# A change to a kernel

A Trainium2 kernel in raw Bass. Each change is traced through the code before it is run; then its result is given, and at the end why.

## The inputs

From the reference program:

~~~python
kernel_name = 'mk_decoder_preln_d1_seqx_r4_23ee3c'
~~~

The reference program's inputs, by name, type and shape:

~~~text
x: float32 [4, 512, 512]
ctx_512: float32 [4, 512, 128]
L0_attn_weight_qkv: float32 [3072, 512]
L0_attn_weight_proj: float32 [512, 2048]
L0_ffn_gate_w: float32 [8, 512]
L0_ffn_w1: float32 [8, 352, 512]
L0_ffn_w2: float32 [8, 352, 512]
L0_ffn_w3: float32 [8, 512, 352]
L0_ffn_sw1: float32 [704, 512]
L0_ffn_sw2: float32 [704, 512]
L0_ffn_sw3: float32 [512, 704]
~~~

## The kernel

This version passes the check below. Parts that the changes do not touch are left out, as marked.

~~~python
from collections import namedtuple
from contextlib import ExitStack
import concourse.bass as bass
from concourse import mybir
P = 128
ALU = mybir.AluOpType
ACT = mybir.ActivationFunctionType
AX_X = mybir.AxisListType.X
F32 = mybir.dt.float32
F32R = mybir.dt.float32r
BF16 = mybir.dt.bfloat16
BATCH, SEQ, HID = 4, 512, 512
TOK_TILES = SEQ // P
TILES = BATCH * TOK_TILES
KC = HID // P
# ... lines 16 to 20 left out
ATT_SCALE = float(D) ** -0.5
# ... lines 22 to 35 left out
class Count:
    def __init__(self, sem, start=0):
        self.sem, self.start, self.n = sem, start, 0
    def mark(self, ins):
        ins.then_inc(self.sem, 1)
        self.n += 1
        return self.start + self.n
    def seal(self, eng, ins):
        eng.wait_ge(self.sem, self.mark(ins))
# ... lines 45 to 130 left out
def turned(pe, dst, src, ident):
    return pe.matmul(dst, src, ident, start=True, stop=True, is_transpose=True)
# ... lines 133 to 138 left out
def gather_moments(eng, count, st, first, n, s_var):
# ... lines 140 to 145 left out
    eng.tensor_scalar(st["ve"][:, tiles], st["mv"][:, tiles, 1], EPS, None, ALU.add).then_inc(s_var, 1)
def roots(eng, count, st, first, n, s_pow, pow_value):
# ... lines 148 to 152 left out
    count.seal(eng, eng.tensor_scalar(nt, nt, -0.5, 1.5, ALU.mult, ALU.add))
    count.seal(eng, eng.tensor_tensor(rstd, rstd, nt, ALU.mult))
KV, XG, XD = 8, 4, 16
# ... lines 156 to 161 left out
VW = 32
# ... lines 163 to 175 left out
             (END + 1, 1): [("x", 0)], (END + 1, 3): [("x_low", 0), ("g", 0)]}
def cross_steps(m):
    ops = []
    for k in range(8):
        at = S_FIRST + S_UNITS * m + 2 * k
        units = [("s", n) for n in (at, at + 1) if n < S_UNITS * ITEMS]
        ops += units[0:1]
        if m < ITEMS:
            ops += [("st", 2 * k + 1), ("st", 2 * k)]
        ops += units[1:]
        if m == 0 and k in ITEM_OUTS:
            ops.append(("out", ITEM_OUTS[k]))
        ops += [("t",) + turn for turn in turns_in(m, k)]
        if 1 <= m <= ITEMS and k % 2:
            ops.append(("pv", k // 2))
        ops += [("f",) + op for op in EARLY_FFN.get((m, k), [])]
        ops.append(("end", k))
    return ops
X_TURNS = FIRST_TURNS + [op[1:] for item in range(ITEMS + 2) for op in cross_steps(item) if op[0] == "t"]
def taken(kind, n):
    return sum(what != "o" for what, _ in X_TURNS[:X_TURNS.index((kind, n)) + 1])
def score_of(u):
    return u // 8 * 2 + u % 2, u % 8 // 2
def block_of(n):
    return n // 8 * 2 + n % 2, n // 2 % TOK_TILES, n ^ 1
# ... lines 201 to 206 stand in the diff
ROWS_PAD = N_PAIR * PAIR
KINDS = EXPERTS + 1
PARTS = 3 * KINDS
TOP = 2
N_ROUTED = (TOP * BATCH * SEQ - EXPERTS) // P + EXPERTS
N_SMALL = EXPERTS + 1
N_BIG = (N_ROUTED - N_SMALL) // 2
assert 2 * N_BIG + N_SMALL == N_ROUTED
N_SLOT = N_BIG + N_SMALL
BIG = 2 * P
SORTED = N_ROUTED * P
THRESHOLDS = BATCH * SEQ // BIG
WC = 3
ROWS_LAST = WIDE - 2 * P
TAIL_TILES = 5
HEAD_TILES = TILES - TAIL_TILES
N_Y = HEAD_TILES + N_ROUTED + TAIL_TILES
RING = 3
Y_RING = 4
SMALL_AT = [(2 * i + 1) * N_SLOT // (2 * N_SMALL) for i in range(N_SMALL)]
BIG_AT = [s for s in range(N_SLOT) if s not in SMALL_AT]
COLUMN = {s: n for n, s in enumerate(BIG_AT + SMALL_AT)}
Step = namedtuple("Step", "x load y opens closes")
def ffn_steps():
    steps = [Step(t, n, t, n == 0, n == 1) for n in range(2) for t in range(2)]
# ... lines 232 to 258 left out
def logits_in(i):
    return range(*LOGITS_FROM[i:i + 2]) if i + 1 < len(LOGITS_FROM) else range(0)
# ... lines 261 to 263 left out
for step_n in range(N_FFN):
    TURNS += [("x", x) for x in turns_of(step_n)] + [("g", t) for t in logits_in(step_n)]
LAST_LOGITS = max(i for i in range(N_FFN) if len(logits_in(i)))
PICK_STEP = LAST_LOGITS + 1
RANK_STEP = PICK_STEP + 2
def mixed_tile(n):
    return n // 4 * 2 + n % 2, n // 2 % 2
def mixed_before(i):
    plan = {4: 4, 5: 8, 6: 13, 7: 18, 8: 23, 9: 28}
    return plan.get(i - TAIL_AT, 0) if i < N_FFN else TOP * TILES
def build(nc, x, ctx_in, w_qkv_t, w_proj_t, gate_t, w1_t, w2_t, w3_t, kinds, out):
    x_v = x.rearrange("b (t p) c -> b p t c", p=P)
    ctx_v = ctx_in.rearrange("b (t p) c -> b p t c", p=P)
    w1_v = w1_t.rearrange("(c p) n -> p c n", p=P)
    w2_v = w2_t.rearrange("(c p) n -> p c n", p=P)
    gate_v = gate_t.rearrange("(c p) e -> p c e", p=P)
    out_v = out.rearrange("b (t p) c -> b p t c", p=P)
    w_v = w_qkv_t.rearrange("(c p) (g n) -> g p c n", p=P, g=GROUPS)
    wo_v = w_proj_t.rearrange("(g h p) n -> g p h n", p=P, g=GROUPS)
    with ExitStack() as whole:
        def sem(name):
            return whole.enter_context(nc.semaphore(name))
        def keep(name, shape, dt=F32):
            return whole.enter_context(nc.sbuf_tensor(name, shape, dt))
        ps = whole.enter_context(nc.psum_tensor("ps", [P, 8, 512], F32))
        res = keep("res", [P, TILES, HID])
        ident = keep("ident", [P, P])
        norm = {n: keep(n, [P, TILES] + w) for n, w in (("stats", [6]), ("mv", [2]), ("ve", []), ("rstd", []),
# ... lines 292 to 297 stand in the diff
        s_dve = sem("s_dve")
        s_var = sem("s_var")
        s_pow = sem("s_pow")
        s_xn = sem("s_xn")
        s_xt = sem("s_xt")
        s_xh = sem("s_xh")
        s_xl = sem("s_xl")
        s_out = sem("s_out")
        s_wp = [sem(f"s_wp{n}") for n in range(NPROJ)]
        s_wo = sem("s_wo")
        s_wh = sem("s_wh")
        s_wl = sem("s_wl")
        s_s = sem("s_s")
        s_max = sem("s_max")
        s_exp = sem("s_exp")
        s_pn = sem("s_pn")
        s_t = sem("s_t")
        s_te = sem("s_te")
        s_pv = sem("s_pv")
        s_ah = sem("s_ah")
        s_al = sem("s_al")
        s_g = sem("s_g")
        s_q = sem("s_q")
        s_ql = sem("s_ql")
        s_tl = sem("s_tl")
        s_res = sem("s_res")
        S_BANK, T_BANK, O_BANK, G_BANK = 0, 2, 4, 6
# ... lines 325 to 335 left out
        s_xkl = sem("s_xkl")
        s_xks = sem("s_xks")
        s_xk3 = [sem(f"s_xk3{n}") for n in range(2)]
        s_xqh = sem("s_xqh")
        s_xql = sem("s_xql")
        s_xqs = sem("s_xqs")
        s_xq3 = [sem(f"s_xq3{n}") for n in range(4)]
        s_xmax = sem("s_xmax")
        s_mh = sem("s_mh")
        s_ml = sem("s_ml")
        s_ms = sem("s_ms")
        s_m3 = [sem(f"s_m3{n}") for n in range(2)]
        s_vx = sem("s_vx")
        s_od = sem("s_od")
        s_to = sem("s_to")
        s_xs = sem("s_xs")
        s_st = sem("s_st")
        s_xe = sem("s_xe")
        s_xpv = sem("s_xpv")
        s_oe = sem("s_oe")
        s_gw = sem("s_gw")
        s_fn = sem("s_fn")
        s_gt = sem("s_gt")
        s_gh = sem("s_gh")
        s_ft = sem("s_ft")
# ... lines 361 to 366 stand in the diff
        s_blank = sem("s_blank")
        s_num = sem("s_num")
        s_pick = sem("s_pick")
        s_rank = sem("s_rank")
        s_place = sem("s_place")
        s_tab = sem("s_tab")
        s_sort = sem("s_sort")
        s_xr = [sem(f"s_xr{n}") for n in range(4)]
        s_wd = [[sem(f"s_w{k}{n}") for n in range(RING)] for k in (1, 2, 3)]
        s_a1, s_a2, s_a3 = (sem(f"s_a{n}") for n in (1, 2, 3))
        s_b1, s_b2, s_b3 = (sem(f"s_b{n}") for n in (1, 2, 3))
        s_h1 = sem("s_h1")
        s_h2 = sem("s_h2")
        s_si = sem("s_si")
        s_hd = sem("s_hd")
        s_ht = sem("s_ht")
        s_hh = sem("s_hh")
        s_hl = sem("s_hl")
        s_y = sem("s_y")
        s_ya = sem("s_ya")
        s_yd = sem("s_yd")
        s_ys = [sem(f"s_ys{n}") for n in range(Y_RING)]
        s_back = [sem(f"s_back{n}") for n in range(8)]
        s_mix = sem("s_mix")
        H1, H2, HT, HY, TURN, LOGIT, RANK = 0, 1, 2, 6, 3, 5, 5
        XST, XS, XO, XT = 0, 3, 6, 7
# ... lines 393 to 399 left out
        xh = sba("xh", [P, KC, BATCH * SEQ], F32R)
        with ExitStack() as come:
            staged = come.enter_context(nc.sbuf_tensor("staged", [P, KC, BATCH * SEQ], F32))
        xl = sba("xl", [P, KC, BATCH * SEQ], F32R)
        wh = sba("wh", [P, KC, NPROJ * P], F32R)
        woh = sba("woh", [P, QPG, HID], F32R)
        with ExitStack() as come:
            w_raw = come.enter_context(nc.sbuf_tensor("w_raw", [P, KC, NPROJ * P], F32))
            wo_raw = come.enter_context(nc.sbuf_tensor("wo_raw", [P, QPG, HID], F32))
        wl = sba("wl", [P, KC, NPROJ * P], F32R)
# ... lines 410 to 455 left out
        def sbc(name, shape, dt=F32):
            return pc.enter_context(nc.sbuf_tensor(name, shape, dt))
        def block_of_weights(n):
            w12h, w3h = sbc(f"w12h{n}", [P, KC, 2, WIDE], F32R), sbc(f"w3h{n}", [P, WC, HID], F32R)
            with ExitStack() as come:
                w12_raw = come.enter_context(nc.sbuf_tensor(f"w12_raw{n}", [P, KC, 2, WIDE], F32))
                w3_raw = come.enter_context(nc.sbuf_tensor(f"w3_raw{n}", [P, WC, HID], F32))
            w12l, w3l = sbc(f"w12l{n}", [P, KC, 2, WIDE], F32R), sbc(f"w3l{n}", [P, WC, HID], F32R)
# ... lines 464 to 468 left out
        x_h = sbc("x_h", [P, 2, KC, P], F32R)
        x_l = sbc("x_l", [P, 2, KC, P], F32R)
        xg = sbc("xg", [P, 2, KC, P])
# ... lines 472 to 483 left out
        share = sbc("share", [P, TOP, TILES])
        pick = sbc("pick", [P, TOP, TILES, EXPERTS])
        chosen = sbc("chosen", [P, TILES, EXPERTS], BF16)
        place_f = sbc("place_f", [P, TOP, TILES])
        place = sbc("place", [P, TOP, TILES], mybir.dt.int32)
        total = sbc("total", [P, EXPERTS])
        counts_e = sbc("counts_e", [P, 2, EXPERTS])
        ends = sbc("ends", [P, 2, EXPERTS])
        begins = sbc("begins", [P, 2, EXPERTS])
        limit = sbc("limit", [P, EXPERTS])
        shift = sbc("shift", [P, EXPERTS])
        grid = sbc("grid", [P, 2, EXPERTS, EXPERTS])
        grid_s = sbc("grid_s", [P, N_SLOT, EXPERTS])
        grid_b = sbc("grid_b", [P, N_SMALL, EXPERTS])
        slot_f = sbc("slot_f", [P, N_SLOT])
        back_f = sbc("back_f", [P, N_SMALL])
        free_f = sbc("free_f", [P, N_SMALL])
        slot_i = sbc("slot_i", [P, N_SLOT], mybir.dt.int32)
        num_i = sbc("num_i", [P, N_BIG], mybir.dt.int32)
        number = sbc("number", [P, N_SLOT])
        back = sbc("back", [P, N_SMALL])
        rev = sbc("rev", [P, EXPERTS])
        full = sbc("full", [P, 2, THRESHOLDS])
        upto = sbc("upto", [P, EXPERTS, EXPERTS])
        before_t = sbc("before_t", [P, P], BF16)
# ... lines 509 to 519 stand in the diff
        k_way = nc.dram_tensor("k_way", (2, X_PART, KV, SEQ), F32).ap()
        q_way = nc.dram_tensor("q_way", (2, X_PART, 2 * XG, SEQ), F32).ap()
        m_way = nc.dram_tensor("m_way", (2, 2, 2, 2, SEQ), F32).ap()
        block = whole.enter_context(nc.Block())
        @block.sync
        def _(sp):
            for b in range(BATCH):
                sp.dma_start(res[:, b * TOK_TILES:(b + 1) * TOK_TILES, :], x_v[b]).then_inc(s_x[b], 16)
                if b == 0:
                    for n in range(NPROJ):
                        sp.dma_start(w_raw[:, :, columns(n)], w_v[0][:, :, columns(n)]).then_inc(s_wp[n], 16)
            sp.dma_start(wo_raw[:, :, :], wo_v[0]).then_inc(s_wo, 16)
            for g in range(GROUPS - 1):
                for n in range(NPROJ):
                    sp.wait_ge(s_g, chains_done(g, last_use(n)))
                    sp.dma_start(w_raw[:, :, columns(n)], w_v[g + 1][:, :, columns(n)]).then_inc(s_wp[n], 16)
                sp.wait_ge(s_g, chains_done(g + 1, TOK_TILES))
                sp.dma_start(wo_raw[:, :, :], wo_v[g + 1]).then_inc(s_wo, 16)
            sp.wait_ge(s_q, N_QKV * GROUPS)
            def context(b):
                if b:
                    sp.wait_ge(s_cp, b)
                    sp.wait_ge(s_vx, b)
                sp.dma_start(ctx_s[:, :, :], ctx_v[b]).then_inc(s_ctx, 16)
            def to_rows(way, hi, lo, s_hi, s_lo, value, s_kept):
# ... lines 545 to 603 left out
            def load_piece(which, load):
# ... lines 605 to 610 left out
                if load >= RING:
                    last = LOAD_LAST[load - RING]
                    if which < 2:
                        sp.wait_ge((s_h1, s_h2)[which], last + 1)
                    else:
                        sp.wait_ge(s_y, last + 1)
                if which < 2:
                    sp.dma_start(w12_raw[buf][:, :, which, :], (w1_v, w2_v)[which][:, :, bass.ds(block * WIDE, WIDE)])\
                        .then_inc(s_wd[which][buf], 16)
                else:
                    sp.dma_start(w3_raw[buf][:, :, :], w3_t[bass.ds(block * WIDE, WC * P), :]
                                 .rearrange("(i p) n -> p i n", p=P)).then_inc(s_wd[which][buf], 16)
# ... lines 623 to 637 left out
            for m in range(ITEMS):
# ... lines 639 to 656 left out
                if m == END - 4:
                    sp.dma_start(gate_s[:, :, :], gate_v).then_inc(s_gw, 16)
# ... lines 659 to 663 left out
            for which in range(3):
                load_piece(which, 1)
# ... lines 666 to 670 left out
            for which in range(3):
                load_piece(which, 2)
# ... lines 673 to 698 left out
        def _(pool):
            pool.memset(ident[:, :], 0.0).then_inc(s_cst, 1)
# ... lines 701 to 704 left out
            pool.affine_select(out=ident[:, :], in_=ident[:, :], compare_op=ALU.not_equal, fill=1.0, base=0,
# ... lines 706 to 746 left out
            def build_values(b):
# ... lines 748 to 752 left out
                for kv in range(KV):
                    ins = pool.tensor_tensor(vx[:, b % 2, kv, :, 0:XD], ctx_h[:, kv],
                                             one.unsqueeze(2).to_broadcast(shape), ALU.mult)
                ins.then_inc(s_vx, 1)
# ... lines 757 to 766 left out
            def add_result(n):
# ... lines 768 to 770 left out
                pool.tensor_tensor(dst, xo[:, n % 2].rearrange("p (t h) d -> p t (h d)", t=TOK_TILES), dst, ALU.add)\
# ... lines 772 to 824 left out
            pool.tensor_scalar(rev[:, :], numbers, -1.0, float(EXPERTS), ALU.mult, ALU.add).then_inc(s_num, 1)
            pool.tensor_scalar(back[:, :], number[:, 0:N_SMALL], -1.0, float(N_SMALL - 1), ALU.mult, ALU.add)\
                .then_inc(s_num, 1)
            for k in range(2):
                pool.tensor_scalar(full[:, k, :], number[:, 0:THRESHOLDS], float(BIG), float(k * P), ALU.mult, ALU.add)\
# ... lines 830 to 847 left out
        def _(pe):
            pe.wait_ge(s_cst, 6)
            def turn_tile(t):
# ... lines 851 to 853 left out
                for c in range(KC):
                    last = turned(pe, ps[:, S_BANK + t % 4, c * P:(c + 1) * P],
                                  staged[:, c, t * P:(t + 1) * P], ident[:, :])
# ... lines 857 to 859 left out
            def project(piece, b, bank, low_of=None):
                toks = slice(b * SEQ, (b + 1) * SEQ)
                parts = [(w[:, c, columns(piece)], xx[:, c, toks]) for w, xx in ((wh, xh), (wl, xh), (wh, xl))
                         for c in range(KC)]
                for n, (lhs, rhs) in enumerate(parts):
                    if low_of is not None and n == 2 * KC:
                        pe.wait_ge(s_xl, low_of)
                    ins = pe.matmul(ps[:, G_BANK + bank, :], lhs, rhs, start=(n == 0), stop=(n == len(parts) - 1))
                ins.then_inc(s_g, 1)
            def turn_v(bank):
                for t in range(TOK_TILES):
                    last = turned(pe, ps[:, T_BANK + bank, t * P:(t + 1) * P], v_t[:, t * P:(t + 1) * P], ident[:, :])
# ... lines 872 to 907 left out
            def turn_up(kind, n):
                if kind == "k":
                    pe.wait_ge(s_cp, n + 1)
                    for i in range(TOK_TILES):
                        ins = turned(pe, ps[:, XT, i * P:(i + 1) * P],
                                     ctx_p[:, i, :], ident[:, :])
                elif kind == "q":
                    pe.wait_ge(s_xn2, TOK_TILES * (n // (KV // 2) + 1))
                    at = n % (KV // 2) * P
                    for i in range(TOK_TILES):
                        ins = turned(pe, ps[:, XT, i * P:(i + 1) * P],
                                     xn[:, i, at:at + P], ident[:, :])
                else:
                    pe.wait_ge(s_ml, n + 1)
                    ins = turned(pe, ps[0:32, XT, 0:P], xm[:, n % 2].rearrange("p s l h -> p (s l h)"), ident[:, :])
                ins.then_inc({"k": s_kt, "q": s_qt, "m": s_mt}[kind], 1)
# ... lines 924 to 949 left out
            def group(g, place):
                for op, c, t, k in walk(place):
# ... lines 952 to 968 left out
                    elif op[0] == "turn":
                        pe.wait_ge(s_pn, N_UNIT * g + op[1] + 1)
                        pe.wait_ge(s_tl, turns_done(g, t) - 1)
                        for j in range(op[1] % TOK_TILES + 1):
                            ins = turned(pe, ps[:, T_BANK + (1 + t) % 2, j * P:(j + 1) * P],
                                               probs[op[1] % 4][:, j * P:(j + 1) * P], ident[:, :])
                        ins.then_inc(s_t, 1)
                    elif op[0] == "pv":
                        b, h = op[1] // QPG, op[1] % QPG
                        pe.wait_ge(s_tl, turns_done(g, t))
                        for j in reversed(range(TOK_TILES)):
                            for v, p in ((vh, pth), (vl, pth), (vh, ptl)):
                                pv = pe.matmul(ps[:, O_BANK + h % 2, j * P:], v[:, b % 2, j, :],
                                                p[:, 4 * j:3 * j + TOK_TILES, :].rearrange("p i n -> p (i n)"),
                                                start=(j == TOK_TILES - 1 and (v, p) == (vh, pth)), stop=True,
                                                skip_group_check=True)
# ... lines 985 to 999 left out
                    elif op[0] == "xt":
                        pe.wait_ge(s_xn, op[1] + 1)
                        chain_taken(g, place, c)
                        for j in range(KC):
                            ins = turned(pe, ps[:, G_BANK + c % 2, j * P:(j + 1) * P],
                                         staged[:, j, op[1] * P:(op[1] + 1) * P], ident[:, :])
                        ins.then_inc(s_g, 1)
# ... lines 1007 to 1022 left out
            def cross(m):
                for op in cross_steps(m):
                    if op[0] == "t":
# ... lines 1026 to 1033 left out
                        else:
                            pe.wait_ge(s_oe, n + 1)
                            for i in range(TOK_TILES):
                                ins = turned(pe, ps[:, XT, i * P:(i + 1) * P], o_t[:, n % 2, i * P:(i + 1) * P],
                                             ident[:, :])
                            ins.then_inc(s_ot, 1)
# ... lines 1040 to 1060 left out
                    elif op[0] == "pv":
# ... lines 1062 to 1069 left out
                        for h in range(XG):
                            ins = pe.matmul(ps[VW * h:VW * (h + 1), XO, :], vx[:, n // KV % 2, n % KV, j, :],
                                            xp[n % 2][:, h, j, :], start=(j == 0), stop=(j == TOK_TILES - 1),
                                            tile_position=(0, VW * h))
                        if j == TOK_TILES - 1:
                            ins.then_inc(s_xpv, 1)
            def bank_of_turn(kind, n):
                at = TURNS.index((kind, n))
                if at == 0:
                    pe.wait_ge(s_xmax, S_UNITS * ITEMS)
                if at >= 2:
                    before, m = TURNS[at - 2]
                    pe.wait_ge(s_gh if before == "g" else s_fl, m + 1)
                return TURN + at % 2
            def turn_row(bank, src):
                for c in range(KC):
                    ins = turned(pe, ps[:, bank, c * P:(c + 1) * P], src[:, c * P:(c + 1) * P], ident[:, :])
                return ins
            def turn_for_logits(t):
                pe.wait_ge(s_fn, t + 1)
                turn_row(bank_of_turn("g", t), fn_all[:, t, :]).then_inc(s_gt, 1)
            def turn_x(n):
                bank = bank_of_turn("x", n)
                if routed(n) is not None:
                    q = routed(n)
                    pe.wait_ge(s_xr[q % 4], 16 * (q // 4) + 16)
                    src = mixed[:, q % 4, :]
                elif n < HEAD_TILES:
                    pe.wait_ge(s_fn, n + 1)
                    src = fn_all[:, n, :]
                else:
# ... lines 1101 to 1114 stand in the diff
                pe.matmul(rank_ps[:, 0:EXPERTS * TILES], before_t[:, :], every, start=True, stop=True)
                for n in range(1, TILES + 1):
                    ins = pe.matmul(rank_ps[:, EXPERTS * n:], ones_b[:, :], every[:, 0:EXPERTS * (TILES + 1 - n)],
                                    start=False, stop=True, skip_group_check=True)
                ins.then_inc(s_rank, 1)
            def hidden(i):
                step = FFN[i]
                buf, xb = step.load % RING, step.x % 2
                first = LOAD_FIRST[step.load] == i
                if X_FIRST[step.x] == i:
                    pe.wait_ge(s_fl, step.x + 1)
                for k in range(2):
                    if first:
                        pe.wait_ge((s_b1, s_b2)[k], step.load + 1)
                    if i:
                        pe.wait_ge((s_si, s_hd)[k], i)
                    products(pe, ps[:, (H1, H2)[k], 0:WIDE],
                             [(f[:, xb, c, :], w[buf][:, c, k, :])
                              for w, f in ((w12h, x_h), (w12l, x_h), (w12h, x_l)) for c in range(KC)])\
                        .then_inc((s_h1, s_h2)[k], 1)
                    if k == 0:
                        for n in turns_of(i):
                            turn_x(n)
            def turn_hidden(i):
                pe.wait_ge(s_hd, i + 1)
                if i:
                    pe.wait_ge(s_hl, i)
                for k in range(WC):
                    n = P if k + 1 < WC else ROWS_LAST
                    ins = turned(pe, ps[0:n, HT, k * P:(k + 1) * P], hid[:, i % 2, k * P:k * P + n], ident[:, :])
                ins.then_inc(s_ht, 1)
            def results(i):
                step = FFN[i]
                buf, n = step.load % RING, step.y
                pe.wait_ge(s_hl, i + 1)
                if LOAD_FIRST[step.load] == i:
                    pe.wait_ge(s_b3, step.load + 1)
                if step.opens and n >= 2:
                    vector = routed(n - 2) is None
                    pe.wait_ge(s_yd if vector else s_ya, taken_by(n - 2, vector))
                pairs = []
                for a, w in ((hh, w3h), (hh, w3l), (hl, w3h)):
                    for k in range(WC):
                        rows = P if k + 1 < WC else ROWS_LAST
                        pairs.append((a[0:rows, i % 2, k, :], w[buf][0:rows, k, :]))
                for m, (lhs, rhs) in enumerate(pairs):
                    ins = pe.matmul(ps[:, HY + n % 2, :], lhs, rhs, start=(step.opens and m == 0),
                                    stop=(step.closes and m == len(pairs) - 1))
                ins.then_inc(s_y, 1)
            for m in range(ITEMS + 1):
                cross(m)
            pe.wait_ge(s_xe, S_UNITS * ITEMS)
            for i in range(N_FFN):
# ... lines 1168 to 1185 stand in the diff
            results(N_FFN - 2)
            results(N_FFN - 1)
        @block.scalar
        def _(act):
            act.nop().then_inc(s_exp, 1)
            act.nop().then_inc(s_te, 1)
            def high(t, bank):
                act.copy(xh[:, :, t * P:(t + 1) * P],
                         ps[:, bank, :].rearrange("p (c n) -> p c n", c=KC)).then_inc(s_xh, 1)
            def early_high(t):
                act.wait_ge(s_xt, t + 1)
                high(t, S_BANK + t % 4)
            def split_in(n, value):
                act.wait_ge(s_wp[n], value)
                act.copy(wh[:, :, columns(n)], w_raw[:, :, columns(n)]).then_inc(s_wh, 1)
            def take(piece, b, bank):
                name = PROJ_ORDER[piece]
                src = ps[:, G_BANK + bank, :]
                if piece == 0:
                    ins = act.copy(kh[:, b % 2, :], src)
                elif piece == 1:
                    ins = act.copy(v_t[:, :], src)
                else:
                    ins = act.mul(qh[:, name, :], src, ATT_SCALE)
                return ins
# ... lines 1211 to 1229 left out
            act.copy(vh[:, 0, :, :], ps[:, T_BANK + 1, :].rearrange("p (j d) -> p j d", j=TOK_TILES)).then_inc(s_te, 1)
            def take_turned(kind, n):
                act.wait_ge({"k": s_kt, "q": s_qt, "m": s_mt}[kind], n + 1)
                if kind == "m":
                    if n >= 2:
                        act.wait_ge(s_ms, 16 * (n - 1))
                    act.copy(m_t[0:32, n % 2, :], ps[0:32, XT, 0:P]).then_inc(s_ta, 1)
                else:
                    if n:
                        act.wait_ge({"k": s_xkl, "q": s_xql}[kind], n)
                    act.copy({"k": k_raw, "q": q_raw}[kind][:, :], ps[:, XT, :]).then_inc(s_ta, 1)
            def group(g, place):
                for op, c, t, k in walk(place):
# ... lines 1243 to 1246 left out
                    elif op[0] == "split_out":
                        if op[1] == 0:
                            act.wait_ge(s_wo, 16 * g + 16)
                        act.copy(woh[:, op[1], :], wo_raw[:, op[1], :]).then_inc(s_wh, 1)
                    elif op[0] == "split_in":
                        split_in(op[1], 16 * g + 32)
                    elif op[0] == "turn":
                        i = op[1] % TOK_TILES
                        act.wait_ge(s_t, turns_done(g, t))
                        act.copy(pth[:, i:4 * i + 1:3, :],
                                 ps[:, T_BANK + (1 + t) % 2, 0:(i + 1) * P].rearrange("p (j n) -> p j n", n=P))\
                           .then_inc(s_te, 1)
                    elif op[0] == "pv":
                        act.wait_ge(s_pv, N_HEAD * g + op[1] + 1)
                        act.copy(ah[:, op[1] % QPG, :], ps[:, O_BANK + op[1] % 2, :]).then_inc(s_ah, 1)
# ... lines 1262 to 1267 left out
                    elif op[0] == "chain":
                        act.wait_ge(s_t, turns_done(g, t))
                        act.copy(vh[:, op[2] % 2, :, :],
                                 ps[:, T_BANK + (1 + t) % 2, :].rearrange("p (j d) -> p j d", j=TOK_TILES))\
                           .then_inc(s_te, 1)
            group(0, FIRST)
            for g in range(1, GROUPS - 1):
                group(g, MIDDLE)
            group(GROUPS - 1, LAST)
            def cross(m):
                for op in cross_steps(m):
                    if op[0] == "st":
                        h, t, n = block_of(op[1])
                        n += S_UNITS * m
                        act.wait_ge(s_st, n + 1)
                        act.activation(xp[m % 2][:, h, t, :], ps[:, XST + n % 3, :], ACT.Exp,
                                       scale=X_SCALE).then_inc(s_xe, 1)
                    elif op[0] == "t" and op[1] != "o":
                        take_turned(op[1], op[2])
                    elif op[:2] == ("f", "g"):
                        take_for_logits(op[2])
                    elif op[:2] == ("f", "x"):
                        high_x(op[2])
                    elif op == ("pv", TOK_TILES - 1):
                        act.wait_ge(s_xpv, m)
                        act.copy(o_t[:, (m - 1) % 2, :], ps[:, XO, :]).then_inc(s_oe, 1)
# ... lines 1294 to 1302 stand in the diff
                    act.wait_ge(s_h2, X_LAST[n - 2] + 1)
                act.copy(x_h[:, n % 2], ps[:, TURN + TURNS.index(("x", n)) % 2, :].rearrange("p (c n) -> p c n", c=KC))\
                    .then_inc(s_fh, 1)
            def high_w(which, load):
                buf = load % RING
                act.wait_ge(s_wd[which][buf], 16 * (load // RING) + 16)
                if which < 2:
                    act.copy(w12h[buf][:, :, which, :], w12_raw[buf][:, :, which, :])\
                        .then_inc((s_a1, s_a2)[which], 1)
                else:
                    act.copy(w3h[buf][:, :, :], w3_raw[buf][:, :, :]).then_inc(s_a3, 1)
            def silu(i):
                act.wait_ge(s_h1, i + 1)
                if i >= 2:
                    act.wait_ge(s_ht, i - 1)
                act.activation(hid[:, i % 2, :], ps[:, H1, 0:WIDE], ACT.Silu).then_inc(s_si, 1)
            def high_hidden(i):
                act.wait_ge(s_ht, i + 1)
                if i >= 2:
                    act.wait_ge(s_y, i - 1)
                act.copy(hh[:, i % 2].rearrange("p k n -> p (k n)"), ps[:, HT, 0:WC * P]).then_inc(s_hh, 1)
            def take_result(n):
                q = routed(n)
                act.wait_ge(s_y, X_LAST[n] + 1)
                if q >= Y_RING:
                    act.wait_ge(s_ys[q % Y_RING], 16 * (q // Y_RING))
                act.copy(y_s[:, q % Y_RING, :], ps[:, HY + n % 2, :]).then_inc(s_ya, 1)
            for m in range(ITEMS + 2):
                cross(m)
            for i in range(N_FFN):
                ahead = FFN[i + 1].load if i + 1 < N_FFN and LOAD_FIRST[FFN[i + 1].load] == i + 1 else None
# ... lines 1334 to 1349 stand in the diff
                    take_result(FFN[i - 2].y)
                if i == PICK_STEP:
                    act.wait_ge(s_lb, 1)
                    act.activation(gprob[:, :, :], logit[:, :, :], ACT.Exp).then_inc(s_la, 1)
            high_hidden(N_FFN - 1)
        @block.vector
        def _(dve):
            dve.nop().then_inc(s_res, 1)
            dve.nop().then_inc(s_tl, 1)
            count = Count(s_dve)
            def low(t, bank):
                dve.wait_ge(s_xh, t + 1)
                cols = slice(t * P, (t + 1) * P)
                dve.tensor_tensor(xl[:, :, cols], ps[:, bank, :].rearrange("p (c n) -> p c n", c=KC),
                                  xh[:, :, cols].bitcast(F32), ALU.subtract).then_inc(s_xl, 1)
            def moments_of(b):
                dve.wait_ge(s_x[b], 16)
                moments(dve, count, res[:, b * TOK_TILES:(b + 1) * TOK_TILES, :], norm, b * TOK_TILES, TOK_TILES, s_var)
            def roots_of(b):
                roots(dve, count, norm, b * TOK_TILES, TOK_TILES, s_pow, b + 1)
            def normal(dst, t):
                return dve.tensor_scalar(dst, res[:, t, :], mv[:, t, 0:1], rstd[:, t:t + 1], ALU.subtract, ALU.mult)
            def turnable(t):
                dve.tensor_scalar(staged[:, :, t * P:(t + 1) * P], res[:, t, :].rearrange("p (c n) -> p c n", c=KC),
                                  mv[:, t, 0:1], rstd[:, t:t + 1], ALU.subtract, ALU.mult).then_inc(s_xn, 1)
            def low_chain(piece, b, bank, value):
                dve.wait_ge(s_q, value)
                src = ps[:, G_BANK + bank, :]
                if piece == 0:
                    ins = dve.tensor_tensor(kl[:, b % 2, :], src, kh[:, b % 2, :].bitcast(F32), ALU.subtract)
                else:
                    h = PROJ_ORDER[piece]
                    ins = dve.scalar_tensor_tensor(ql[:, h, :], src, ATT_SCALE, qh[:, h, :].bitcast(F32), ALU.mult,
                                                   ALU.subtract)
                ins.then_inc(s_ql, 1)
# ... lines 1385 to 1399 left out
            def maxima(g, u):
                w = (u % TOK_TILES + 1) * P
                dve.wait_ge(s_s, N_UNIT * g + u + 1)
                dve.tensor_tensor_reduce(probs[u % 4][:, 0:w], ps[:, S_BANK + u % 2, 0:w], mask[:, SEQ - w:],
                                         -1.0, LARGEST, ALU.add, ALU.min,
# ... lines 1405 to 1439 left out
            def maximum(u, bank):
# ... lines 1441 to 1445 left out
                dve.tensor_reduce(xmax[:, m % 2, h % 2, h // 2, i:i + 1], ps[:, bank, :], AX_X, ALU.max,
# ... lines 1447 to 1465 left out
            def output(tile, bank, ready):
                dve.wait_ge(s_g, ready)
                dve.tensor_tensor(res[:, tile, :], ps[:, bank, :], res[:, tile, :], ALU.add).then_inc(s_res, 1)
# ... lines 1469 to 1593 left out
                    elif op[:2] == ("f", "x_low"):
                        low_x(op[2])
                    if op[0] == "end" and m < ITEMS:
                        norm_piece(m // KV, m % KV, op[1])
                    if op[:2] == ("t", "o"):
                        n = op[2]
                        dve.wait_ge(s_ot, n + 1)
                        o = ps[:, XT, :].rearrange("p (g d) -> p g d", d=VW)
                        pending = n, count.mark(dve.reciprocal(xrec[:, :], o[:, :, XD]))
            def normal_row(dst, t):
                normal(dst, t).then_inc(s_fn, 1)
            def early_row(t):
                if t == 0:
                    dve.wait_ge(s_qt, KV // 2 * BATCH)
                normal_row(fn_all[:, t, :], t)
            def low_x(n):
                dve.wait_ge(s_fh, n + 1)
                dve.tensor_tensor(x_l[:, n % 2], ps[:, TURN + TURNS.index(("x", n)) % 2, :].rearrange("p (c n) -> p c n", c=KC),
                                  x_h[:, n % 2].bitcast(F32), ALU.subtract).then_inc(s_fl, 1)
            def low_w(which, load):
                buf = load % RING
                dve.wait_ge((s_a1, s_a2, s_a3)[which], load + 1)
                if which < 2:
                    lo, hi, raw = w12l[buf][:, :, which, :], w12h[buf][:, :, which, :], w12_raw[buf][:, :, which, :]
                else:
# ... lines 1619 to 1624 stand in the diff
                        .then_inc((s_a1, s_a2)[which], 1)
                else:
                    dve.tensor_copy(w3h[0][:, :, :], w3_raw[0][:, :, :]).then_inc(s_a3, 1)
                low_w(which, 0)
            def gated(i):
                dve.wait_ge(s_h2, i + 1)
                dve.wait_ge(s_si, i + 1)
                dve.tensor_tensor(hid[:, i % 2, :], ps[:, H2, 0:WIDE], hid[:, i % 2, :], ALU.mult).then_inc(s_hd, 1)
            def low_hidden(i):
                dve.wait_ge(s_hh, i + 1)
                dve.tensor_tensor(hl[:, i % 2].rearrange("p k n -> p (k n)"), ps[:, HT, 0:WC * P],
                                  hh[:, i % 2].rearrange("p k n -> p (k n)").bitcast(F32), ALU.subtract).then_inc(s_hl, 1)
            def add_result(n):
                t = tile_of(n)
                dve.wait_ge(s_y, X_LAST[n] + 1)
                if n == N_Y - 1:
                    dve.wait_ge(s_mix, TOP * TILES)
                dve.tensor_tensor(res[:, t, :], ps[:, HY + n % 2, :], res[:, t, :], ALU.add).then_inc(s_yd, 1)
            def mix(n):
                t, r = mixed_tile(n)
                if r:
                    dve.wait_ge(s_mix, n - 1)
                elif t < TILES - 1:
                    dve.wait_ge(s_yd, t + 1)
                dve.wait_ge(s_back[n % 8], 16 * (n // 8) + 16)
                dve.scalar_tensor_tensor(res[:, t, :], mixed[:, n % 8, :], share[:, r, t:t + 1], res[:, t, :],
                                         ALU.mult, ALU.add).then_inc(s_mix, 1)
# ... lines 1652 to 1655 left out
            def softmax_and_picks():
                dve.wait_ge(s_lg, TILES)
                count.seal(dve, dve.tensor_reduce(gmax[:, :], gate_ps, AX_X, ALU.max))
                dve.tensor_tensor(logit[:, :, :], gate_ps, spread(gmax[:, :]), ALU.subtract).then_inc(s_lb, 1)
                dve.wait_ge(s_la, 1)
                count.seal(dve, dve.tensor_reduce(gmax[:, :], gprob[:, :, :], AX_X, ALU.add))
# ... lines 1662 to 1664 left out
                for r in range(TOP):
                    count.seal(dve, dve.tensor_reduce(share[:, r, :], gprob[:, :, :], AX_X, ALU.max))
                    count.seal(dve, dve.tensor_tensor(ghit[:, :, :], gprob[:, :, :], spread(share[:, r, :]), ALU.is_equal))
                    count.seal(dve, dve.tensor_tensor(ghit[:, :, :], ghit[:, :, :], per_tile(rev[:, :]), ALU.mult))
                    count.seal(dve, dve.tensor_reduce(gkey[:, :], ghit[:, :, :], AX_X, ALU.max))
                    count.seal(dve, dve.tensor_tensor(pick[:, r], ghit[:, :, :], spread(gkey[:, :]), ALU.is_equal))
                    if r == 0:
                        count.seal(dve, dve.tensor_scalar(ghit[:, :, :], pick[:, 0], -4.0, None, ALU.mult))
                        count.seal(dve, dve.tensor_tensor(gprob[:, :, :], gprob[:, :, :], ghit[:, :, :], ALU.add))
                dve.tensor_tensor(chosen[:, :, :], pick[:, 0], pick[:, 1], ALU.add).then_inc(s_pick, 1)
            def places():
# ... lines 1676 to 1681 left out
                count.seal(dve, dve.tensor_reduce(counts_e[:, :, :], grid[:, :, :, :], AX_X, ALU.add))
# ... lines 1683 to 1685 left out
                count.seal(dve, dve.tensor_reduce(ends[:, :, :], grid[:, :, :, :], AX_X, ALU.add))
                count.seal(dve, dve.tensor_tensor(begins[:, :, :], ends[:, :, :], counts_e[:, :, :], ALU.subtract))
                count.seal(dve, dve.tensor_scalar(limit[:, :], counts_e[:, 1, :], float(BIG), None, ALU.mult))
                count.seal(dve, dve.tensor_scalar(shift[:, :], begins[:, 0, :], -float(P), float((N_ROUTED - 1) * P),
                                                  ALU.mult, ALU.add))
                count.seal(dve, dve.scalar_tensor_tensor(shift[:, :], ends[:, 1, :], -float(BIG), shift[:, :],
                                                         ALU.mult, ALU.add))
# ... lines 1693 to 1696 left out
                count.seal(dve, dve.tensor_tensor(gpos[:, :, :], rank, per_tile(total[:, :]), ALU.add))
                count.seal(dve, dve.tensor_tensor(ghit[:, :, :], ghit[:, :, :], gpos[:, :, :], ALU.add))
                for r in range(TOP):
                    count.seal(dve, dve.tensor_tensor(pick[:, r], pick[:, r], ghit[:, :, :], ALU.mult))
                    count.seal(dve, dve.tensor_reduce(place_f[:, r, :], pick[:, r], AX_X, ALU.add))
                dve.tensor_copy(place[:, :, :], place_f[:, :, :]).then_inc(s_place, 1)
            def slots():
# ... lines 1704 to 1710 left out
                count.seal(dve, dve.tensor_reduce(slot_f[:, :], grid_s[:, :, :], AX_X, ALU.add))
                count.seal(dve, dve.tensor_tensor(grid_b[:, :, :], along(back[:, :], N_SMALL), over(ends[:, 0, :], N_SMALL),
                                                  ALU.is_ge))
                count.seal(dve, dve.tensor_reduce(back_f[:, :], grid_b[:, :, :], AX_X, ALU.add))
                count.seal(dve, dve.tensor_scalar(free_f[:, :], back_f[:, :], float(EXPERTS), None, ALU.is_ge))
                count.seal(dve, dve.scalar_tensor_tensor(small, small, float(EXPERTS), free_f[:, :], ALU.subtract, ALU.mult))
                count.seal(dve, dve.tensor_tensor(small, small, back_f[:, :], ALU.add))
# ... lines 1718 to 1721 left out
            for i in range(N_FFN):
# ... lines 1723 to 1738 left out
                for t in logits_in(i + 1):
# ... lines 1740 to 1754 left out
                if TAIL_AT - 1 - TAIL_TILES <= i < TAIL_AT - 1:
                    normal_row(fn[:, i - (TAIL_AT - 1 - TAIL_TILES), :], HEAD_TILES + i - (TAIL_AT - 1 - TAIL_TILES))
                for n in range(mixed_before(i), mixed_before(i + 1)):
                    mix(n)
            low_hidden(N_FFN - 1)
            add_result(N_Y - 1)
def kernel(x, ctx_512, L0_attn_weight_qkv, L0_attn_weight_proj, L0_ffn_gate_w, L0_ffn_w1, L0_ffn_w2, L0_ffn_w3,
           L0_ffn_sw1, L0_ffn_sw2, L0_ffn_sw3):
    import numpy as np
    import concourse.bacc as bacc
    from concourse.bass_utils import run_bass_kernel_spmd
    f32 = np.float32
    def rows(experts, shared):
        experts = np.asarray(experts)
        n = experts.shape[0] * experts.shape[1]
        all_rows = np.zeros((ROWS_PAD, HID), f32)
        all_rows[:n] = experts.reshape(n, HID)
        all_rows[n:ROWS] = np.asarray(shared)
        return all_rows
    kinds = np.zeros((PARTS, ROWS_PAD), np.dtype("bfloat16"))
    for part in range(3):
        for e in range(KINDS):
            kinds[part * KINDS + e, e * WIDE:(e + 1) * WIDE if e < EXPERTS else ROWS] = 1
    arrays = {
        "x": np.ascontiguousarray(x),
# ... lines 1780 to 1786 stand in the diff
        "kinds": kinds,
    }
    nc = bacc.Bacc("TRN2", target_bir_lowering=False, num_devices=1)
    args = [nc.dram_tensor(f"in_{n}", a.shape, mybir.dt.from_np(a.dtype), kind="ExternalInput").ap()
            for n, a in arrays.items()]
    out = nc.dram_tensor("out", (BATCH, SEQ, HID), F32, kind="ExternalOutput").ap()
    build(nc, *args, out)
    r = run_bass_kernel_spmd(nc, [{f"in_{n}": a for n, a in arrays.items()}], core_ids=[0])
    return r.results[0]["out"]
~~~

## The check

Each version is built for the chip and then run in the instruction-level simulator with its race detector on. The run must end, and the outputs must be finite and agree with the reference within bounds. A version can fail by a data race, a semaphore race, a deadlock, NaN or inf, wrong values, a read of memory that it has not written, or a refusal by the build. The simulator fills memory that was never written with NaN and refuses most reads of bytes that still belong to an earlier tile.

## Change 1, to the kernel above

~~~diff
--- before.py
+++ after.py
@@ -201,6 +201,7 @@
 def half_of(h, rows):
     return slice(h % 2 * SLOT, h % 2 * SLOT + rows)
 EXPERTS, WIDE, SHARED = 8, 352, 704
+GW = P // KC
 ROWS = EXPERTS * WIDE + SHARED
 PAIR = 2 * P
 N_PAIR = 2 * (-(-ROWS // (2 * PAIR)))
@@ -292,6 +293,7 @@
                                                         ("nt", []))}
         mv, rstd = norm["mv"], norm["rstd"]
         ones = keep("ones", [P, 1])
+        same = keep("same", [P, EXPERTS])
         half = keep("half", [P, TOK_TILES])
         s_x = [sem(f"s_x{b}") for b in range(BATCH)]
         s_cst = sem("s_cst")
@@ -361,6 +363,9 @@
         s_fh = sem("s_fh")
         s_fl = sem("s_fl")
         s_lg = sem("s_lg")
+        s_lp = sem("s_lp")
+        s_lc = sem("s_lc")
+        s_same = sem("s_same")
         s_la = sem("s_la")
         s_lb = sem("s_lb")
         s_zero = sem("s_zero")
@@ -509,11 +514,13 @@
         ones_b = sbc("ones_b", [P, P], BF16)
         weights_1 = block_of_weights(1)
         sbc("behind", [P, 3 * SEQ + 160])
-        gate_s = sbc("gate_s", [P, KC, EXPERTS])
+        gate_s = sbc("gate_s", [P, KC, GW])
+        part_s = sbc("part_s", [P, 2, P])
         weights = [block_of_weights(0), weights_1, weights_2]
         w12_raw, w3_raw, w12h, w12l, w3h, w3l = ([w[k] for w in weights] for k in range(6))
         pc.close()
         gate_ps = ps[:, LOGIT, 0:EXPERTS * TILES].rearrange("p (t e) -> p t e", t=TILES)
+        part_ps = ps[:, LOGIT, P:2 * P]
         rank_ps = ps[:, RANK, 0:EXPERTS * (TILES + 1)]
         rows_x = nc.dram_tensor("rows_x", (SORTED, HID), F32).ap()
         rows_y = nc.dram_tensor("rows_y", (SORTED, HID), F32).ap()
@@ -1101,14 +1108,20 @@
                     pe.wait_ge(s_fn, TILES + TAIL_TILES)
                     src = fn[:, tile_of(n) - HEAD_TILES, :]
                 turn_row(bank, src).then_inc(s_ft, 1)
-            def logits(t):
+            def logit_parts(t):
                 pe.wait_ge(s_gh, t + 1)
                 if t == 0:
                     pe.wait_ge(s_gw, 16)
                 for c in range(KC):
-                    ins = pe.matmul(gate_ps[:, t, :], xg[:, t % 2, c, :], gate_s[:, c, :], start=(c == 0), stop=True,
-                                    skip_group_check=True)
-                ins.then_inc(s_lg, 1)
+                    ins = pe.matmul(part_ps[GW * c:GW * (c + 1), :], gate_s[:, c, :], xg[:, t % 2, c, :],
+                                    start=True, stop=True, tile_position=(0, GW * c))
+                ins.then_inc(s_lp, 1)
+            def logits(t):
+                pe.wait_ge(s_lc, t + 1)
+                if t == 0:
+                    pe.wait_ge(s_same, 1)
+                pe.matmul(gate_ps[:, t, :], part_s[:, t % 2, :], same[:, :], start=True, stop=True,
+                          skip_group_check=True).then_inc(s_lg, 1)
             def ranks():
                 pe.wait_ge(s_pick, 1)
                 every = chosen[:, :, :].rearrange("p t e -> p (t e)")
@@ -1168,18 +1181,23 @@
                 hidden(i)
                 if i == 0:
                     cross(ITEMS + 1)
-                    logits(0)
+                    logit_parts(0)
                     pe.wait_ge(s_od, ITEMS)
                 for t in logits_in(i):
                     turn_for_logits(t)
+                    if t > logits_in(i)[0] + 1 or t == 1:
+                        logits(max(t - 2, 0))
                     if t > logits_in(i)[0]:
-                        logits(t - 1)
+                        logit_parts(t - 1)
                 if i:
                     turn_hidden(i - 1)
                 if len(logits_in(i)):
-                    logits(logits_in(i)[-1])
+                    logits(logits_in(i)[-2])
+                    logit_parts(logits_in(i)[-1])
                 if i >= 2:
                     results(i - 2)
+                if len(logits_in(i)):
+                    logits(logits_in(i)[-1])
                 if i == RANK_STEP:
                     ranks()
             turn_hidden(N_FFN - 1)
@@ -1294,9 +1312,14 @@
             def take_for_logits(t):
                 act.wait_ge(s_gt, t + 1)
                 if t >= 2:
-                    act.wait_ge(s_lg, t - 1)
+                    act.wait_ge(s_lp, t - 1)
                 act.copy(xg[:, t % 2], ps[:, TURN + TURNS.index(("g", t)) % 2, :].rearrange("p (c n) -> p c n", c=KC))\
                     .then_inc(s_gh, 1)
+            def take_part(t):
+                act.wait_ge(s_lp, t + 1)
+                if t >= 2:
+                    act.wait_ge(s_lg, t - 1)
+                act.copy(part_s[:, t % 2, :], part_ps).then_inc(s_lc, 1)
             def high_x(n):
                 act.wait_ge(s_ft, n + 1)
                 if n >= 2:
@@ -1334,16 +1357,22 @@
                 if ahead is not None and ahead > 1:
                     high_w(0, ahead)
                 silu(i)
+                if i == 0:
+                    take_part(0)
                 for n in turns_of(i):
                     high_x(n)
                 for t in logits_in(i):
                     take_for_logits(t)
+                    if t > logits_in(i)[0]:
+                        take_part(t - 1)
                 if ahead == 1:
                     high_w(0, ahead)
                 if ahead is not None:
                     high_w(1, ahead)
                 if i:
                     high_hidden(i - 1)
+                if len(logits_in(i)):
+                    take_part(logits_in(i)[-1])
                 if i and LOAD_FIRST[FFN[i].load] == i:
                     high_w(2, FFN[i].load)
                 if i >= 2 and routed(FFN[i - 2].y) is not None:
@@ -1619,6 +1648,9 @@
                     lo, hi, raw = w3l[buf][:, :, :], w3h[buf][:, :, :], w3_raw[buf][:, :, :]
                 dve.tensor_tensor(lo, raw, hi.bitcast(F32), ALU.subtract).then_inc((s_b1, s_b2, s_b3)[which], 1)
             def first_w(which):
+                if which == 0:
+                    dve.tensor_reduce(same[:, :], ident[:, :].rearrange("p (c e) -> p e c", c=KC)[:, 0:EXPERTS, :], AX_X,
+                                      ALU.add).then_inc(s_same, 1)
                 dve.wait_ge(s_wd[which][0], 16)
                 if which < 2:
                     dve.tensor_copy(w12h[0][:, :, which, :], w12_raw[0][:, :, which, :])\
@@ -1780,7 +1812,7 @@
         "ctx": np.ascontiguousarray(ctx_512),
         "w_qkv_t": np.ascontiguousarray(np.asarray(L0_attn_weight_qkv).T),
         "w_proj_t": np.ascontiguousarray(np.asarray(L0_attn_weight_proj).T),
-        "gate_t": np.ascontiguousarray(np.asarray(L0_ffn_gate_w).T),
+        "gate_t": np.pad(np.asarray(L0_ffn_gate_w).T, ((0, 0), (0, GW - EXPERTS))),
         "w1_t": np.ascontiguousarray(rows(L0_ffn_w1, L0_ffn_sw1).T),
         "w2_t": np.ascontiguousarray(rows(L0_ffn_w2, L0_ffn_sw2).T),
         "w3_t": rows(np.asarray(L0_ffn_w3).transpose(0, 2, 1), np.asarray(L0_ffn_sw3).T),
~~~

### Trace

1. The hunks, in the diff's order.
- `GW = P // KC`, which is 32.
- `same` [P, 8] joins the lifelong buffers (32 bytes per partition).
- New semaphores `s_lp`, `s_lc`, `s_same`.
- `gate_s` grows from 4×8 to 4×32 floats, and `part_s` [P, 2, 128] is new, both after `behind` and before `block_of_weights(0)`. `part_ps` is bank 5, columns 128 to 255.
- PE: `logits` splits into `logit_parts` (four column-tiled matmuls) and `logits` (one matmul with `same`).
- The PE step loop interleaves the two.
- ACT: `take_for_logits` waits on `s_lp`; new `take_part` fills `part_s` and enters the ACT step loop.
- DVE: `first_w(0)` makes `same` from `ident`.
- Host: `gate_t` is padded to 32 columns.

2. Are the sums the same? `gate_t` becomes (512, 32), so `gate_v` gives [128, 4, 32], equal to `gate_s`. Part c has lhsT `gate_s[:, c, :]` (K=128, M=32) and rhs `xg[:, t % 2, c, :]` (N=128). Its output is [32, 128] at partitions 32c, and partition 32c+e holds expert e's partial sum. `same` sums `ident[p, 32c+e]` over c, with X the innermost axis c after `"p (c e) -> p e c"` and e cut to 0..7. That is 1 exactly where p mod 32 = e. The second matmul gives [token, e] = the sum over c of part[32c+e, token]. Rows 8 to 31 of each group are zero from the padding and meet zeros in `same`. The logits agree.

3. Are the operands legal? Output starts are 0, 32, 64 and 96, and `tile_position=(0, GW * c)` matches them, as the Trainium skill's TensorE page requires. The ACT copy reads fp32 PSUM and writes SBUF. The DVE reduce has one SBUF input. All are allowed.

4. Does a `start=True` destroy something? Per the Trainium skill's PSUM page it clears bits over bank × written quadrants and leaves the data. No logit accumulates across instructions now: each part and each logit is one matmul with start and stop. Earlier tiles' columns in `gate_ps` stay. `gate_ps` uses columns 0..127, `part_ps` 128..255, all in bank 5. `rank_ps` reaches column 135 and touches old parts, but its first matmul clears the bank's bits, so later columns overwrite; it waits for `s_pick`, after all logits.

5. Which order does the PE give? `logit_parts(0)` needs `s_gh` 1 before the loop over `logits_in(0)`, and the `t == 1` case implies that range begins at 1; `LOGITS_FROM` is left out. Trips: t=1: turn 1, `logits(0)`. t=2: turn 2, parts 1. t=3: turn 3, `logits(1)`, parts 2. At the end, with last L: `logits(L-1)`, parts L, `results(i - 2)`, `logits(L)`. A later range a..L starts with turn a, then turn a+1 and parts a, then turn a+2, `logits(a)`, parts a+1. Each tile is counted once, so `s_lg` ends at 16. A one-element range would fail at `logits_in(i)[-2]`; the printed lines do not give the lengths.

6. Can ACT read bank 5 while the PE writes it? Parts t is followed on the PE by no bank-5 write until `logits(t)`, which holds `pe.wait_ge(s_lc, t + 1)`, and `s_lc` rises when `take_part(t)` completes. Parts t+1 come after that in PE order. So ACT never reads beside a write, and `part_ps` needs only one copy. The DVE reads `gate_ps` after `s_lg` 16. Old score reads of bank 5 precede: `bank_of_turn` at 0 waits for all `s_xmax`.

7. Do the two-slot buffers hold? `part_s[:, t % 2]` is rewritten by tile t after `s_lg >= t - 1`, so after `logits(t-2)`. For t=2 the value is 1, set by `logits(0)`. `xg[:, t % 2]` is rewritten after `s_lp >= t - 1`, so after parts t-2, its last readers. Both close.

8. Can PE and ACT block each other in step 0? ACT runs `silu(0)`, then `take_part(0)`, then `high_x` for `turns_of(0)`. The PE runs `hidden(0)` with its turns before parts 0. A turn waits for the one two places earlier. Printed early operations place x 0 and g 0 first, so one or two step-0 turns need only `s_fl` 1 and `s_gh` 1, both met earlier. A third would need `high_x(1)`, behind `take_part(0)`. The list is left out; however, `ffn_steps` uses x 0 at steps 0 and 2 and x 1 at 1 and 3, and `high_x(2)` waits for x 0's last use, so a third turn there has no purpose.
Turn g 2 may wait for `s_fl` 2, from the DVE's `low_x(1)`, which waits for `high_x(1)`, which ACT reaches once parts 0 are done; the PE issued those already.

9. A middle trip: ACT takes g 3 (`s_lp` 2, met by parts 1), then `take_part(2)` waits for parts 3rd (`s_lp` 3) and `s_lg` 1. The PE does turn 3, `logits(1)` on `s_lc` 2 from the earlier `take_part(1)`, then parts 2 on `s_gh` 3. It advances.
At the end of a step the PE needs `turn_hidden(i - 1)` before parts L; ACT runs `high_hidden(i - 1)`, fed by that turn, before `take_part(L)`. `results(i - 2)` needs hidden data ACT copied in step i-1. `logits(L)` follows it and needs only `take_part(L)`. No cycle appears. `softmax_and_picks` gets its sixteenth `s_lg` from step `LAST_LOGITS`, one before `PICK_STEP`.

10. Is `same` ready and `ident` readable? `ident` is finished before the PE's `s_cst` 6, and DVE work such as `low` follows PE turns through `s_xh`, which orders it. The PE waits `s_same` 1 at its first logit. `same` lives in `whole`, so nothing overlays it.

11. Does the layout shift matter? Growth is 384 + 1024 + 32 = 1440 bytes per partition, and `weights` block 0 moves by it, while `gate_s` and block 0 are loaded during the cross phase. Whether the moved bytes meet a live cross-phase buffer or the limit rests on allocations left out; no total can be formed. `part_s` itself is first written only after `cross(ITEMS + 1)` has been issued on the PE.

12. Does the padded array reach the device right? The padded transpose replaces `np.ascontiguousarray`; its memory order may be column-major, but its shape and values are right. A copy by value is unaffected; the runner is not printed.

13. Forecast: the arithmetic, bank use, slots and waits close. The riskiest new access is ACT's read of `part_ps` in the bank the PE also writes, closed by `pe.wait_ge(s_lc, t + 1)` ahead of the next write. The remaining doubt is the unseen layout around block 0. A pass is expected.

Verdict before the run: it passes the check (chance of passing: 76 in 100).

### Result

The version passed the check.

## Why change 1 passed

A near version failed with a data race:

~~~text
PsumBankConflict: PSUM bank conflict (core 0): PE WRITE(ps) and the earlier Activation READ(ps) both use PSUM bank 5, partitions 0-31, and nothing orders them: the earlier instruction is Activation instruction #1348 and engine PE is only synchronized with Activation instructions through #1347.
Prior Instruction I-17696 : ACT TensorCopy wait:S[s_lp]>=2 out=[dt.float32@part_s_set+128:[[256, 128], [1, 128]]] in=[dt.float32@ps_set+2816:[[4096, 128], [1, 128]]]  update:S[s_lc]++1
[cut]
~~~

From that version to this one:

~~~diff
--- before.py
+++ after.py
@@ -521,5 +521,5 @@
         pc.close()
         gate_ps = ps[:, LOGIT, 0:EXPERTS * TILES].rearrange("p (t e) -> p t e", t=TILES)
-        part_ps = [ps[:, LOGIT, (1 + n) * P:(2 + n) * P] for n in range(2)]
+        part_ps = ps[:, LOGIT, P:2 * P]
         rank_ps = ps[:, RANK, 0:EXPERTS * (TILES + 1)]
         rows_x = nc.dram_tensor("rows_x", (SORTED, HID), F32).ap()
@@ -1113,8 +1113,6 @@
                 if t == 0:
                     pe.wait_ge(s_gw, 16)
-                if t >= 2:
-                    pe.wait_ge(s_lc, t - 1)
                 for c in range(KC):
-                    ins = pe.matmul(part_ps[t % 2][GW * c:GW * (c + 1), :], gate_s[:, c, :], xg[:, t % 2, c, :],
+                    ins = pe.matmul(part_ps[GW * c:GW * (c + 1), :], gate_s[:, c, :], xg[:, t % 2, c, :],
                                     start=True, stop=True, tile_position=(0, GW * c))
                 ins.then_inc(s_lp, 1)
@@ -1188,13 +1186,13 @@
                 for t in logits_in(i):
                     turn_for_logits(t)
+                    if t > logits_in(i)[0] + 1 or t == 1:
+                        logits(max(t - 2, 0))
                     if t > logits_in(i)[0]:
                         logit_parts(t - 1)
-                    if t > logits_in(i)[0] + 1 or t == 1:
-                        logits(max(t - 2, 0))
                 if i:
                     turn_hidden(i - 1)
                 if len(logits_in(i)):
+                    logits(logits_in(i)[-2])
                     logit_parts(logits_in(i)[-1])
-                    logits(logits_in(i)[-2])
                 if i >= 2:
                     results(i - 2)
@@ -1322,5 +1320,5 @@
                 if t >= 2:
                     act.wait_ge(s_lg, t - 1)
-                act.copy(part_s[:, t % 2, :], part_ps[t % 2]).then_inc(s_lc, 1)
+                act.copy(part_s[:, t % 2, :], part_ps).then_inc(s_lc, 1)
             def high_x(n):
                 act.wait_ge(s_ft, n + 1)
~~~

The weakest point is bank 5: the PE writes `part_ps` and `gate_ps` there, and ACT reads it in `take_part`. The Trainium skill's PSUM page says two engines on one bank × quadrant collide even on disjoint columns; the message applies that rule to bank 5, partitions 0-31.

Here every `logit_parts(t)` follows `logits(t - 1)` on the PE, and that holds `pe.wait_ge(s_lc, t + 1)` in its own index. So `take_part(t - 1)` has finished before parts t are written.

The near version gave each parity its own columns, issued `logit_parts` before the preceding `logits`, and guarded it with `pe.wait_ge(s_lc, t - 1)`. That covers `take_part(t - 2)` only. The named ACT read waits for `s_lp` 2 and reads `ps_set+2816` = 5·512 + 256, so it is `take_part(1)`. The PE instruction is cut; likely it is `logit_parts(2)`, c = 0, on partitions 0-31. Its `s_gh` wait of 3 reaches `take_for_logits(2)`, the ACT copy just before `take_part(1)`, which fits "through #1347". Its `s_lc` wait asks only 1. Separate columns gave no protection. Moving `logits` ahead does, and makes both the second columns and the weaker wait unnecessary.

On a chip. No chip run of this version is shown, and a pass in the simulator leaves that open.

The trace in hindsight. The forecast was right. Step 6 decided it: no bank-5 write lies between parts t and `logits(t)`, whose `s_lc` wait covers ACT's read. Step 5 had the issue order it needs. 384 + 1024 + 32 = 1440 bytes, `rank_ps` ends at column 135, and the waits of step 9 recount correctly.

Steps 5, 8, 11 and 12 leaned on left-out lines: range lengths, turn lists, the layout and the runner. For the simulator, the pass settles the one-element range, the turn order, the shifted layout and the padded array.

To carry over. When a new PSUM intermediate shares a bank with other matmul outputs, check that every later PE write to that bank waits for the latest read by another engine; disjoint columns and a wait on the read before last do not suffice.
